# LSTM step: placement of the cell-tanh result and the split of the recurrent matmuls on the tensor engine

A Trainium2 kernel in raw Bass, reviewed for correctness before it was run.

## The reference

~~~python
import numpy as np
import jax
import jax.numpy as jnp
def _softmax(x, axis=-1):
    return jax.nn.softmax(x, axis=axis)
def _gelu(x):
    return jax.nn.gelu(x, approximate=True)
def _silu(x):
    return jax.nn.silu(x)
def _sigmoid(x):
    return jax.nn.sigmoid(x)
def _layernorm(x, axis=-1, eps=1e-05):
    m = jnp.mean(x, axis=axis, keepdims=True)
    v = jnp.var(x, axis=axis, keepdims=True)
    return (x - m) / jnp.sqrt(v + eps)
def _scatter_add(tgt, idx, src, axis=0):
    return tgt.at[idx].add(src)
def _segment_sum(src, seg, n):
    return jax.ops.segment_sum(src, seg, n)
kernel_name = 'mk_cond_resid_d1_seqx_r4_355262'
def setup_inputs(seed: int=0):
    np.random.seed(seed)
    _w = jnp.asarray
    def _rec_inputs():
        import jax
        import jax.numpy as jnp
        _rk = jax.random.key(seed)
        x = -0.000125 + 0.9999 * jax.random.normal(jax.random.fold_in(_rk, 1), (8, 512, 256), jnp.float32)
        _lenS = 512 - jax.random.randint(jax.random.fold_in(_rk, 7), (8,), 0, max(1, 512 // 4) + 1, jnp.int32)
        _lenS2 = 512 - jax.random.randint(jax.random.fold_in(_rk, 8), (8,), 0, max(1, 512 // 4) + 1, jnp.int32)
        cond_1024 = -0.00493535 + 1.00056 * jax.random.normal(jax.random.fold_in(_rk, 11), (8, 256), jnp.float32)
        return (x, cond_1024)
    x, cond_1024 = _rec_inputs()
    def _L0_cond_setup():
        import jax, jax.numpy as jnp
        import numpy as np
        import math
        N, T, D, H = (64, 128, 256, 256)
        def lstm_forward(x, h0, Wx, Wh, b):
            Hd = h0.shape[1]
            xW = jnp.einsum('ntd,dg->ntg', x, Wx) + b
            c0 = jnp.zeros_like(h0)
            def step(carry, xw_t):
                prev_h, prev_c = carry
                a = xw_t + prev_h @ Wh
                i = jax.nn.sigmoid(a[:, :Hd])
                f = jax.nn.sigmoid(a[:, Hd:2 * Hd])
                o = jax.nn.sigmoid(a[:, 2 * Hd:3 * Hd])
                g = jnp.tanh(a[:, 3 * Hd:])
                next_c = f * prev_c + i * g
                next_h = o * jnp.tanh(next_c)
                return ((next_h, next_c), next_h)
            (_, _), hs = jax.lax.scan(step, (h0, c0), jnp.swapaxes(xW, 0, 1))
            return jnp.swapaxes(hs, 0, 1)
        key = jax.random.key(seed)
        k1, k2, k3, k4 = jax.random.split(key, 4)
        x = jax.random.normal(k1, (N, T, D), dtype=jnp.float32)
        h0 = jax.random.normal(k2, (N, H), dtype=jnp.float32)
        Wx = jax.random.normal(k3, (D, 4 * H), dtype=jnp.float32) / math.sqrt(D)
        Wh = jax.random.normal(k4, (H, 4 * H), dtype=jnp.float32) / math.sqrt(H)
        b = jnp.zeros((4 * H,), dtype=jnp.float32)
        return {'x': x, 'h0': h0, 'Wx': Wx, 'Wh': Wh, 'b': b}
    _L0_cond_all = _L0_cond_setup()
    _L0_cond_in = {k: v for k, v in _L0_cond_all.items() if k in ('Wx', 'Wh', 'b')}
    del _L0_cond_all
    return {'x': x, 'cond_1024': cond_1024, 'L0_cond_Wx': _L0_cond_in['Wx'], 'L0_cond_Wh': _L0_cond_in['Wh'], 'L0_cond_b': _L0_cond_in['b']}
def reference(x, cond_1024, L0_cond_Wx, L0_cond_Wh, L0_cond_b):
    import jax
    import jax.numpy as jnp
    def _L0_cond_ref(x, h0, Wx, Wh, b):
        import jax, jax.numpy as jnp
        import numpy as np
        import math
        N, T, D, H = (64, 128, 256, 256)
        def lstm_forward(x, h0, Wx, Wh, b):
            Hd = h0.shape[1]
            xW = jnp.einsum('ntd,dg->ntg', x, Wx) + b
            c0 = jnp.zeros_like(h0)
            def step(carry, xw_t):
                prev_h, prev_c = carry
                a = xw_t + prev_h @ Wh
                i = jax.nn.sigmoid(a[:, :Hd])
                f = jax.nn.sigmoid(a[:, Hd:2 * Hd])
                o = jax.nn.sigmoid(a[:, 2 * Hd:3 * Hd])
                g = jnp.tanh(a[:, 3 * Hd:])
                next_c = f * prev_c + i * g
                next_h = o * jnp.tanh(next_c)
                return ((next_h, next_c), next_h)
            (_, _), hs = jax.lax.scan(step, (h0, c0), jnp.swapaxes(xW, 0, 1))
            return jnp.swapaxes(hs, 0, 1)
        return lstm_forward(x, h0, Wx, Wh, b)
    x = x + _L0_cond_ref(x, cond_1024, L0_cond_Wx, L0_cond_Wh, L0_cond_b)
    return x
_drawn_inputs = setup_inputs
def setup_inputs(seed=0):
    import zlib
    import numpy as np
    out = dict(_drawn_inputs(seed))
    spreads = {'L0_cond_b': (0.0, 0.1)}
    factors = {}
    for name, (base, spread) in spreads.items():
        noise = np.random.default_rng([zlib.crc32(name.encode()), seed]).standard_normal(out[name].shape)
        drawn = base * np.exp(spread * noise) if base else spread * noise
        out[name] = jnp.asarray(drawn.astype(out[name].dtype))
    for name, factor in factors.items():
        out[name] = (out[name] * factor).astype(out[name].dtype)
    return out
~~~

## The kernel before

This version passed the check below.

~~~python
import concourse.bass as bass
from concourse import mybir
from contextlib import ExitStack
def lstm_residual(nc, x, h0, Wx, Wh, b, out):
    fp32 = mybir.dt.float32
    bf16 = mybir.dt.bfloat16
    ALU = mybir.AluOpType
    ACT = mybir.ActivationFunctionType
    AX = mybir.AxisListType
    N, T, D = x.shape
    HID = h0.shape[1]
    P = 128
    KD = D // P
    C = HID // P
    G = 4
    REF_GATE = [3, 1, 0, 2]
    PARTS = 3
    TS = 16
    COLS = TS * N
    HALVES = 2
    STEPS = TS * HALVES
    TURNS = T // STEPS
    GROUPS = T // TS
    TILES = C * G
    PIECES = 2
    PS = TS // PIECES
    EARLY = 2
    ctx = ExitStack()
    with ctx:
        def sb(name, shape, dt=fp32):
            return ctx.enter_context(nc.sbuf_tensor(name, shape, dt))
        def ps(name, shape, dt=fp32):
            return ctx.enter_context(nc.psum_tensor(name, shape, dt))
        def sem(name):
            return ctx.enter_context(nc.semaphore(name))
        wx = sb("wx", [P, KD, G * HID])
        wh = sb("wh", [P, C, G * HID])
        wh_rest = sb("wh_rest", [P, C, G * HID])
        wh_part = [sb(f"wh_part{p}", [P, C, G * HID], bf16) for p in range(PARTS)]
        bias_raw = sb("bias_raw", [P, TILES])
        bias = sb("bias", [P, TILES])
        ident = sb("ident", [P, P])
        ident_bf = sb("ident_bf", [P, P], bf16)
        x_rows = [sb(f"x_rows{h}", [COLS, D]) for h in range(HALVES)]
        xT = [sb(f"xT{h}", [P, KD, COLS]) for h in range(HALVES)]
        XZ = [sb(f"XZ{h}", [P, PARTS * TILES * COLS]) for h in range(HALVES)]
        h0_rows = sb("h0_rows", [N, HID])
        H = [sb(f"H{h}", [P, C * PARTS * COLS]) for h in range(HALVES)]
        H0 = sb("H_init", [P, C * PARTS * N])
        halves = sb("halves", [P, C, PS * N])
        h_half = [sb(f"h_half{p}", [P, C, PS * N]) for p in range(PIECES)]
        yT = sb("yT", [P, C, COLS])
        y_rows = sb("y_rows", [COLS, D])
        X = [[sb(f"X{p}{c}", [P, 1 + G, N]) for c in range(C)] for p in range(2)]
        FI = [sb(f"FI{c}", [P, 2, N]) for c in range(C)]
        tanh_c = [sb(f"tanh_c{c}", [P, N]) for c in range(C)]
        Z = [[ps(f"Z{p}{c}", [P, 512]) for c in range(C)] for p in range(2)]
        XP = [ps(f"XP{p}", [P, 512]) for p in range(2)]
        xT_ps = ps("xT_ps", [P, 512])
        y_ps = ps("y_ps", [P, 512])
        wx_in = sem("wx_in")
        wh_in = sem("wh_in")
        bias_in = sem("bias_in")
        h0_in = sem("h0_in")
        x_in = [sem(f"x_in{h}") for h in range(HALVES)]
        consts_made = sem("consts_made")
        ident_bf_made = sem("ident_bf_made")
        bias_made = sem("bias_made")
        wh_split = sem("wh_split")
        h0_T = sem("h0_T")
        h0_copied = sem("h0_copied")
        H0_split = sem("H0_split")
        xT_made = sem("xT_made")
        xT_copied = sem("xT_copied")
        xp_made = sem("xp_made")
        xp_copied = sem("xp_copied")
        xz_rest = sem("xz_rest")
        z_done = [sem(f"z_done{c}") for c in range(C)]
        summed = [sem(f"summed{c}") for c in range(C)]
        gates_done = [sem(f"gates_done{c}") for c in range(C)]
        fi_done = [sem(f"fi_done{c}") for c in range(C)]
        S_done = [sem(f"S_done{c}") for c in range(C)]
        tanh_done = [sem(f"tanh_done{c}") for c in range(C)]
        H_done = [sem(f"H_done{c}") for c in range(C)]
        rest_done = [sem(f"rest_done{c}") for c in range(C)]
        state_done = [sem(f"state_done{c}") for c in range(C)]
        half_done = sem("half_done")
        yT_done = sem("yT_done")
        y_made = sem("y_made")
        y_copied = sem("y_copied")
        y_out = sem("y_out")
        H_val = [t[:, :].rearrange("q (c p t n) -> q c p t n", c=C, p=PARTS, t=TS) for t in H]
        H_up = [t[:, :].bitcast(bf16).rearrange("q (c p t n u) -> q c p t n u", c=C, p=PARTS, t=TS, u=2) for t in H]
        H0_val = H0[:, :].rearrange("q (p c n) -> q p c n", c=C, p=PARTS)
        H0_up = H0[:, :].bitcast(bf16).rearrange("q (p c n u) -> q p c n u", c=C, p=PARTS, u=2)
        XZ_val = [t[:, :].rearrange("q (p j t) -> q p j t", p=PARTS, j=TILES) for t in XZ]
        XZ_up = [t[:, :].bitcast(bf16).rearrange("q (p j t u) -> q p j t u", p=PARTS, j=TILES, u=2) for t in XZ]
        def gate_w(w, k, g, c):
            at = REF_GATE[g] * HID + c * P
            return w[:, k, at:at + P]
        MMS = TILES * KD
        def proj_step(m):
            return 1 + m * 12 // MMS
        block = ctx.enter_context(nc.Block())
        def turns(eng, body):
            body(0, True, False)
            with eng.Fori(1, TURNS - 1) as i:
                body(i, False, False)
            body(TURNS - 1, False, True)
        @block.sync
        def _(sp):
            def load_x(i, half):
                t0 = i * STEPS + half * TS
                src = x[:, bass.ds(t0, TS), :].rearrange("n t d -> t n d")
                sp.dma_start(x_rows[half][:, :], src).then_inc(x_in[half], 16)
            def store_y(t0):
                dst = out[:, bass.ds(t0, TS), :].rearrange("n t d -> t n d")
                sp.dma_start(dst, y_rows[:, :]).then_inc(y_out, 16)
            sp.dma_start(h0_rows[:, :], h0).then_inc(h0_in, 16)
            load_x(0, 0)
            sp.dma_start(wx[:, :, :], Wx.rearrange("(k p) n -> p k n", p=P)).then_inc(wx_in, 16)
            for g in range(G):
                for c in range(C):
                    at = REF_GATE[g] * HID + c * P
                    j = c * G + g
                    sp.dma_start(bias_raw[:, j:j + 1], b[at:at + P].rearrange("(p a) -> p a", a=1)).then_inc(bias_in, 16)
            load_x(0, 1)
            def body(i, first, last):
                for half in range(HALVES):
                    g = i * HALVES + half
                    if not last:
                        sp.wait_ge(xT_made, g + 1)
                        load_x(i + 1, half)
                    if not (first and half == 0):
                        sp.wait_ge(y_copied, g)
                        store_y(i * STEPS + half * TS - TS)
            turns(sp, body)
            sp.wait_ge(y_copied, GROUPS)
            store_y(T - TS)
            sp.wait_ge(y_out, 16 * GROUPS)
        @block.gpsimd
        def _(pool):
            nc.gpsimd.memset(ident[:, :], 0.0).then_inc(consts_made, 1)
            nc.gpsimd.memset(halves[:, :, :], 0.5).then_inc(consts_made, 1)
            pool.wait_ge(consts_made, 2)
            nc.gpsimd.affine_select(out=ident[:, :], in_=ident[:, :], compare_op=ALU.not_equal, fill=1.0, base=0,
                                    pattern=[[-1, P]], channel_multiplier=1).then_inc(consts_made, 1)
            def split_xz(g, half, j0, j1):
                lot = j0 // (j1 - j0)
                lots = TILES // (j1 - j0)
                pool.wait_ge(xp_copied, g * TILES + j1)
                for p in range(1, PARTS):
                    if p > 1:
                        pool.wait_ge(xz_rest, (g * lots + lot) * (PARTS - 1) + p - 1)
                    nc.gpsimd.tensor_tensor(XZ_val[half][:, p, j0:j1, :], XZ_val[half][:, p - 1, j0:j1, :],
                                            XZ_up[half][:, p - 1, j0:j1, :, 1], ALU.subtract).then_inc(xz_rest, 1)
            def residual(g, half, piece):
                done = g * TS + (piece + 1) * PS
                for c in range(C):
                    pool.wait_ge(H_done[c], done)
                if not (isinstance(g, int) and g == 0):
                    pool.wait_ge(y_made, g)
                pool.wait_ge(xT_copied, g + 1)
                s0, s1 = piece * PS, (piece + 1) * PS
                nc.gpsimd.tensor_tensor(h_half[piece][:, :, :], H_val[half][:, :, 0, s0:s1, :].rearrange("q c t n -> q c (t n)"),
                                        halves[:, :, :], ALU.mult).then_inc(half_done, 1)
                pool.wait_ge(half_done, g * PIECES + piece + 1)
                nc.gpsimd.tensor_tensor(yT[:, :, s0 * N:s1 * N], h_half[piece][:, :, :], xT[half][:, :, s0 * N:s1 * N],
                                        ALU.add).then_inc(yT_done, 1)
            for j in range(0, TILES, 2):
                split_xz(0, 0, j, j + 2)
            def body(i, first, last):
                for half in range(HALVES):
                    g = i * HALVES + half
                    more = not (last and half == 1)
                    if not (first and half == 0):
                        residual(g - 1, 1 - half, 1)
                    for j in range(0, TILES // 2, 2):
                        if more:
                            split_xz(g + 1, 1 - half, j, j + 2)
                    residual(g, half, 0)
                    for j in range(TILES // 2, TILES, 2):
                        if more:
                            split_xz(g + 1, 1 - half, j, j + 2)
            turns(pool, body)
            residual(GROUPS - 1, 1, 1)
        @block.scalar
        def _(act):
            act.dma_start(wh[:, :, :], Wh.rearrange("(k p) n -> p k n", p=P)).then_inc(wh_in, 16)
            def copy_xT(g, half):
                act.wait_ge(xT_made, g + 1)
                if not isinstance(g, int) or g >= 2:
                    act.wait_ge(yT_done, (g - 1) * PIECES)
                nc.scalar.activation(xT[half][:, :, :].rearrange("p k c -> p (k c)"), xT_ps[:, 0:KD * COLS],
                                     ACT.Copy).then_inc(xT_copied, 1)
            def copy_xp(g, half, j):
                act.wait_ge(xp_made, g * TILES + j + 1)
                nc.scalar.activation(XZ_val[half][:, 0, j, :], XP[j % 2][:, 0:COLS], ACT.Identity,
                                     bias=bias[:, j:j + 1], scale=1.0 if j % G == 0 else 0.5).then_inc(xp_copied, 1)
            def copy_y(g):
                act.wait_ge(y_made, g + 1)
                if not (isinstance(g, int) and g == 0):
                    act.wait_ge(y_out, 16 * g)
                nc.scalar.activation(y_rows[:, :], y_ps[:, 0:D], ACT.Copy).then_inc(y_copied, 1)
            act.wait_ge(h0_T, 1)
            nc.scalar.activation(H0[:, 0:C * N], y_ps[:, 0:C * N], ACT.Copy, scale=2.0).then_inc(h0_copied, 1)
            copy_xT(0, 0)
            act.wait_ge(bias_made, 2)
            for j in range(TILES):
                copy_xp(0, 0, j)
            def step(t, s):
                par = s % 2
                for c in range(C):
                    act.wait_ge(summed[c], t + 1)
                    nc.scalar.activation(X[par][c][:, 1:1 + G, :].rearrange("q g n -> q (g n)"),
                                         Z[par][c][:, PARTS * G * N:(PARTS + 1) * G * N],
                                         ACT.Tanh).then_inc(gates_done[c], 1)
                for c in range(C):
                    act.wait_ge(S_done[c], t + 2)
                    nc.scalar.activation(tanh_c[c][:, :], X[1 - par][c][:, 0, :], ACT.Tanh,
                                         scale=0.5).then_inc(tanh_done[c], 1)
            def body(i, first, last):
                for half in range(HALVES):
                    g = i * HALVES + half
                    more = not (last and half == 1)
                    for s in range(TS):
                        step(i * STEPS + half * TS + s, s)
                        if s == 0 and more:
                            copy_xT(g + 1, 1 - half)
                        if s == 2 and not (first and half == 0):
                            copy_y(g - 1)
                        for j in range(TILES):
                            if more and proj_step(KD * j + KD - 1) + 1 == s:
                                copy_xp(g + 1, 1 - half, j)
            turns(act, body)
            copy_y(GROUPS - 1)
        @block.vector
        def _(dve):
            for c in range(C):
                nc.vector.memset(X[0][c][:, 0, :], 0.0).then_inc(S_done[c], 1)
            dve.wait_ge(consts_made, 3)
            nc.vector.tensor_copy(ident_bf[:, :], ident[:, :]).then_inc(ident_bf_made, 1)
            dve.wait_ge(bias_in, 16 * TILES)
            nc.vector.tensor_scalar(bias[:, :], bias_raw[:, :], 0.5, None, ALU.mult).then_inc(bias_made, 1)
            dve.wait_ge(bias_made, 1)
            nc.vector.tensor_copy(bias[:, 0:TILES:G], bias_raw[:, 0:TILES:G]).then_inc(bias_made, 1)
            dve.wait_ge(wh_in, 16)
            sig = slice(0, 3 * HID)
            tan = slice(3 * HID, 4 * HID)
            nc.vector.tensor_scalar(wh[:, :, sig], wh[:, :, sig], 0.25, None, ALU.mult).then_inc(wh_split, 1)
            nc.vector.tensor_scalar(wh[:, :, tan], wh[:, :, tan], 0.5, None, ALU.mult).then_inc(wh_split, 1)
            dve.wait_ge(wh_split, 2)
            nc.vector.tensor_copy(wh_part[0][:, :, :], wh[:, :, :]).then_inc(wh_split, 1)
            dve.wait_ge(wh_split, 3)
            nc.vector.tensor_tensor(wh_rest[:, :, :], wh[:, :, :], wh_part[0][:, :, :],
                                    ALU.subtract).then_inc(wh_split, 1)
            dve.wait_ge(wh_split, 4)
            nc.vector.tensor_copy(wh_part[1][:, :, :], wh_rest[:, :, :]).then_inc(wh_split, 1)
            dve.wait_ge(wh_split, 5)
            nc.vector.tensor_tensor(wh_part[2][:, :, :], wh_rest[:, :, :], wh_part[1][:, :, :],
                                    ALU.subtract).then_inc(wh_split, 1)
            dve.wait_ge(h0_copied, 1)
            for p in range(1, PARTS):
                if p > 1:
                    dve.wait_ge(H0_split, p - 1)
                nc.vector.tensor_tensor(H0_val[:, p, :, :], H0_val[:, p - 1, :, :], H0_up[:, p - 1, :, :, 1],
                                        ALU.subtract).then_inc(H0_split, 1)
            def add_parts(t, s, c):
                z = Z[s % 2][c]
                dve.wait_ge(z_done[c], t + 1)
                nc.vector.tensor_reduce(z[:, PARTS * G * N:(PARTS + 1) * G * N],
                                        z[:, 0:PARTS * G * N].rearrange("q (p m) -> q m p", p=PARTS),
                                        axis=AX.X, op=ALU.add).then_inc(summed[c], 1)
            def products(t, s, c):
                now = X[s % 2][c]
                dve.wait_ge(gates_done[c], t + 1)
                nc.vector.scalar_tensor_tensor(out=FI[c][:, :, :], in0=now[:, 2:4, :], scalar=1.0,
                                               in1=now[:, 0:2, :], op0=ALU.add, op1=ALU.mult).then_inc(fi_done[c], 1)
            def cell(t, s, c):
                dve.wait_ge(fi_done[c], t + 1)
                nc.vector.scalar_tensor_tensor(out=X[1 - s % 2][c][:, 0, :], in0=FI[c][:, 0, :], scalar=0.5,
                                               in1=FI[c][:, 1, :], op0=ALU.mult, op1=ALU.add).then_inc(S_done[c], 1)
            def state(t, half, s, c):
                dve.wait_ge(tanh_done[c], t + 1)
                nc.vector.scalar_tensor_tensor(out=H_val[half][:, c, 0, s, :], in0=X[s % 2][c][:, 4, :], scalar=1.0,
                                               in1=tanh_c[c][:, :], op0=ALU.add, op1=ALU.mult).then_inc(H_done[c], 1)
            def rest(t, half, s, c, p, before, after):
                dve.wait_ge(before, t + 1)
                nc.vector.tensor_tensor(H_val[half][:, c, p + 1, s, :], H_val[half][:, c, p, s, :],
                                        H_up[half][:, c, p, s, :, 1], ALU.subtract).then_inc(after, 1)
            def step(t, half, s):
                add_parts(t, s, 0)
                products(t, s, 0)
                add_parts(t, s, 1)
                cell(t, s, 0)
                products(t, s, 1)
                state(t, half, s, 0)
                cell(t, s, 1)
                rest(t, half, s, 0, 0, H_done[0], rest_done[0])
                rest(t, half, s, 0, 1, rest_done[0], state_done[0])
                state(t, half, s, 1)
                rest(t, half, s, 1, 0, H_done[1], rest_done[1])
                rest(t, half, s, 1, 1, rest_done[1], state_done[1])
            def body(i, first, last):
                for half in range(HALVES):
                    if not first:
                        dve.wait_ge(half_done, (i * HALVES + half - 1) * PIECES)
                    for s in range(TS):
                        step(i * STEPS + half * TS + s, half, s)
            turns(dve, body)
        @block.tensor
        def _(pe):
            def transpose_x(g, half, i):
                pe.wait_ge(x_in[half], 16 * (i + 1))
                if not (isinstance(g, int) and g == 0):
                    pe.wait_ge(xT_copied, g)
                for k in range(KD):
                    last = nc.tensor.transpose(xT_ps[:, k * COLS:(k + 1) * COLS], x_rows[half][:, k * P:(k + 1) * P],
                                               ident[:, :])
                last.then_inc(xT_made, 1)
            def project(g, half, m):
                j, k = divmod(m, KD)
                if m == 0:
                    pe.wait_ge(xT_copied, g + 1)
                if k == 0 and not (isinstance(g, int) and g == 0 and j < 2):
                    pe.wait_ge(xp_copied, g * TILES + j - 1)
                mm = nc.tensor.matmul(XP[j % 2][:, 0:COLS], gate_w(wx, k, j % G, j // G), xT[half][:, k, :],
                                      start=k == 0, stop=k == KD - 1)
                if k == KD - 1:
                    mm.then_inc(xp_made, 1)
            def transpose_y(g):
                pe.wait_ge(yT_done, (g + 1) * PIECES)
                if not (isinstance(g, int) and g == 0):
                    pe.wait_ge(y_copied, g)
                for c in range(C):
                    last = nc.tensor.transpose(y_ps[:, c * P:(c + 1) * P], yT[:, c, :], ident[:, :])
                last.then_inc(y_made, 1)
            def open_step(g, half, s):
                if s == 0:
                    pe.wait_ge(xz_rest, (g + 1) * (TILES // 2) * (PARTS - 1))
                for c in range(C):
                    nc.tensor.matmul(Z[s % 2][c][:, 0:PARTS * G * N], ident_bf[:, :],
                                     XZ_up[half][:, :, c * G:(c + 1) * G, s * N:(s + 1) * N, 1],
                                     start=True, stop=False, skip_group_check=True)
            def recur(half, s, k, c, gates, moving, last_k):
                z = Z[s % 2][c][:, 0:PARTS * G * N].rearrange("q (p g n) -> q p g n", p=PARTS, g=G)
                for g in gates:
                    for part in wh_part:
                        mm = nc.tensor.matmul(z[:, :, g, :], gate_w(part, k, g, c), moving, start=False, stop=last_k,
                                              skip_group_check=True)
                if last_k:
                    mm.then_inc(z_done[c], 1)
            pe.wait_ge(consts_made, 3)
            pe.wait_ge(h0_in, 16)
            for c in range(C):
                mm = nc.tensor.transpose(y_ps[:, c * N:(c + 1) * N], h0_rows[:, c * P:(c + 1) * P], ident[0:N, 0:N])
            mm.then_inc(h0_T, 1)
            transpose_x(0, 0, 0)
            pe.wait_ge(wx_in, 16)
            for m in range(MMS):
                project(0, 0, m)
            pe.wait_ge(ident_bf_made, 1)
            open_step(0, 0, 0)
            pe.wait_ge(wh_split, 6)
            def body(i, first, last):
                for half in range(HALVES):
                    g = i * HALVES + half
                    more = not (last and half == 1)
                    for s in range(TS):
                        t = i * STEPS + half * TS + s
                        start = first and half == 0 and s == 0
                        if start:
                            moving = [H0_up[:, :, k, :, 1] for k in range(C)]
                        elif s == 0:
                            moving = [H_up[1 - half][:, k, :, TS - 1, :, 1] for k in range(C)]
                        else:
                            moving = [H_up[half][:, k, :, s - 1, :, 1] for k in range(C)]
                        if start:
                            pe.wait_ge(H0_split, PARTS - 1)
                        else:
                            pe.wait_ge(state_done[0], t)
                        recur(half, s, 0, 0, range(G), moving[0], False)
                        recur(half, s, 0, 1, range(EARLY), moving[0], False)
                        if not start:
                            pe.wait_ge(state_done[1], t)
                        recur(half, s, 1, 0, range(G), moving[1], True)
                        recur(half, s, 0, 1, range(EARLY, G), moving[0], False)
                        recur(half, s, 1, 1, range(G), moving[1], True)
                        if s < TS - 1:
                            open_step(g, half, s + 1)
                        elif more:
                            open_step(g + 1, 1 - half, 0)
                        if s == 0 and more:
                            transpose_x(g + 1, 1 - half, i + half)
                        if s == 1 and not (first and half == 0):
                            transpose_y(g - 1)
                        for m in range(MMS):
                            if more and proj_step(m) == s:
                                project(g + 1, 1 - half, m)
            turns(pe, body)
            transpose_y(GROUPS - 1)
_INS = ["x", "cond_1024", "L0_cond_Wx", "L0_cond_Wh", "L0_cond_b"]
_OUT = ((8, 512, 256), "float32")
def kernel(**inputs):
    import numpy as _np
    import concourse.bacc as _bacc
    from concourse import mybir as _mybir
    from concourse.bass_utils import run_bass_kernel_spmd as _run
    nc = _bacc.Bacc("TRN2", target_bir_lowering=False, num_devices=1)
    arrays, args = {}, []
    for name in _INS:
        a = _np.ascontiguousarray(inputs[name])
        arrays[f"in_{name}"] = a
        args.append(nc.dram_tensor(f"in_{name}", a.shape, _mybir.dt.from_np(a.dtype), kind="ExternalInput").ap())
    args.append(nc.dram_tensor("out_0", _OUT[0], _mybir.dt.from_np(_np.dtype(_OUT[1])), kind="ExternalOutput").ap())
    lstm_residual(nc, *args)
    r = _run(nc, [arrays], core_ids=[0])
    return r.results[0]["out_0"]
~~~

## The change

The change shortens the per-step chain of the LSTM. ScalarE now writes tanh of the cell state into spare columns of the step's own PSUM bank, `Z[par][c][:, TANH_C]`, and VectorE reads it there for the hidden state, so the SBUF tiles `tanh_c` go away. The recurrent matmuls are counted in single weight loads instead of whole gates, so that `EARLY = 7` of the twelve k=0 loads of the second output chunk can run before TensorE waits for the second half of the previous hidden state.

~~~diff
--- before.py
+++ after.py
@@ -23,9 +23,10 @@
     GROUPS = T // TS
     TILES = C * G
     PIECES = 2
     PS = TS // PIECES
-    EARLY = 2
+    LOADS = G * PARTS
+    EARLY = 7
     ctx = ExitStack()
     with ctx:
         def sb(name, shape, dt=fp32):
             return ctx.enter_context(nc.sbuf_tensor(name, shape, dt))
@@ -52,13 +53,14 @@
         yT = sb("yT", [P, C, COLS])
         y_rows = sb("y_rows", [COLS, D])
         X = [[sb(f"X{p}{c}", [P, 1 + G, N]) for c in range(C)] for p in range(2)]
         FI = [sb(f"FI{c}", [P, 2, N]) for c in range(C)]
-        tanh_c = [sb(f"tanh_c{c}", [P, N]) for c in range(C)]
         Z = [[ps(f"Z{p}{c}", [P, 512]) for c in range(C)] for p in range(2)]
         XP = [ps(f"XP{p}", [P, 512]) for p in range(2)]
         xT_ps = ps("xT_ps", [P, 512])
         y_ps = ps("y_ps", [P, 512])
+        SUMS = slice(PARTS * G * N, (PARTS + 1) * G * N)
+        TANH_C = slice(SUMS.stop, SUMS.stop + N)
         wx_in = sem("wx_in")
         wh_in = sem("wh_in")
         bias_in = sem("bias_in")
         h0_in = sem("h0_in")
@@ -212,13 +214,13 @@
                 par = s % 2
                 for c in range(C):
                     act.wait_ge(summed[c], t + 1)
                     nc.scalar.activation(X[par][c][:, 1:1 + G, :].rearrange("q g n -> q (g n)"),
-                                         Z[par][c][:, PARTS * G * N:(PARTS + 1) * G * N],
+                                         Z[par][c][:, SUMS],
                                          ACT.Tanh).then_inc(gates_done[c], 1)
                 for c in range(C):
                     act.wait_ge(S_done[c], t + 2)
-                    nc.scalar.activation(tanh_c[c][:, :], X[1 - par][c][:, 0, :], ACT.Tanh,
+                    nc.scalar.activation(Z[par][c][:, TANH_C], X[1 - par][c][:, 0, :], ACT.Tanh,
                                          scale=0.5).then_inc(tanh_done[c], 1)
             def body(i, first, last):
                 for half in range(HALVES):
                     g = i * HALVES + half
@@ -267,9 +269,9 @@
                                         ALU.subtract).then_inc(H0_split, 1)
             def add_parts(t, s, c):
                 z = Z[s % 2][c]
                 dve.wait_ge(z_done[c], t + 1)
-                nc.vector.tensor_reduce(z[:, PARTS * G * N:(PARTS + 1) * G * N],
+                nc.vector.tensor_reduce(z[:, SUMS],
                                         z[:, 0:PARTS * G * N].rearrange("q (p m) -> q m p", p=PARTS),
                                         axis=AX.X, op=ALU.add).then_inc(summed[c], 1)
             def products(t, s, c):
                 now = X[s % 2][c]
@@ -282,9 +284,9 @@
                                                in1=FI[c][:, 1, :], op0=ALU.mult, op1=ALU.add).then_inc(S_done[c], 1)
             def state(t, half, s, c):
                 dve.wait_ge(tanh_done[c], t + 1)
                 nc.vector.scalar_tensor_tensor(out=H_val[half][:, c, 0, s, :], in0=X[s % 2][c][:, 4, :], scalar=1.0,
-                                               in1=tanh_c[c][:, :], op0=ALU.add, op1=ALU.mult).then_inc(H_done[c], 1)
+                                               in1=Z[s % 2][c][:, TANH_C], op0=ALU.add, op1=ALU.mult).then_inc(H_done[c], 1)
             def rest(t, half, s, c, p, before, after):
                 dve.wait_ge(before, t + 1)
                 nc.vector.tensor_tensor(H_val[half][:, c, p + 1, s, :], H_val[half][:, c, p, s, :],
                                         H_up[half][:, c, p, s, :, 1], ALU.subtract).then_inc(after, 1)
@@ -341,14 +343,14 @@
                 for c in range(C):
                     nc.tensor.matmul(Z[s % 2][c][:, 0:PARTS * G * N], ident_bf[:, :],
                                      XZ_up[half][:, :, c * G:(c + 1) * G, s * N:(s + 1) * N, 1],
                                      start=True, stop=False, skip_group_check=True)
-            def recur(half, s, k, c, gates, moving, last_k):
+            def recur(s, k, c, first, end, moving, last_k):
                 z = Z[s % 2][c][:, 0:PARTS * G * N].rearrange("q (p g n) -> q p g n", p=PARTS, g=G)
-                for g in gates:
-                    for part in wh_part:
-                        mm = nc.tensor.matmul(z[:, :, g, :], gate_w(part, k, g, c), moving, start=False, stop=last_k,
-                                              skip_group_check=True)
+                for n in range(first, end):
+                    g, part = divmod(n, PARTS)
+                    mm = nc.tensor.matmul(z[:, :, g, :], gate_w(wh_part[part], k, g, c), moving, start=False,
+                                          stop=last_k, skip_group_check=True)
                 if last_k:
                     mm.then_inc(z_done[c], 1)
             pe.wait_ge(consts_made, 3)
             pe.wait_ge(h0_in, 16)
@@ -378,15 +380,15 @@
                         if start:
                             pe.wait_ge(H0_split, PARTS - 1)
                         else:
                             pe.wait_ge(state_done[0], t)
-                        recur(half, s, 0, 0, range(G), moving[0], False)
-                        recur(half, s, 0, 1, range(EARLY), moving[0], False)
+                        recur(s, 0, 0, 0, LOADS, moving[0], False)
+                        recur(s, 0, 1, 0, EARLY, moving[0], False)
                         if not start:
                             pe.wait_ge(state_done[1], t)
-                        recur(half, s, 1, 0, range(G), moving[1], True)
-                        recur(half, s, 0, 1, range(EARLY, G), moving[0], False)
-                        recur(half, s, 1, 1, range(G), moving[1], True)
+                        recur(s, 1, 0, 0, LOADS, moving[1], True)
+                        recur(s, 0, 1, EARLY, LOADS, moving[0], False)
+                        recur(s, 1, 1, 0, LOADS, moving[1], True)
                         if s < TS - 1:
                             open_step(g, half, s + 1)
                         elif more:
                             open_step(g + 1, 1 - half, 0)
~~~

## The check

The check is the build for the chip, then a run in the instruction-level simulator with its race detector on. The run must end, and the outputs must be finite and agree with the reference within bounds. The ways it can end:

A. it passes
B. a data race: two accesses to the same memory (SBUF, PSUM or DRAM) that nothing orders, a PSUM bank conflict among them
C. a semaphore race: a wait that different increments can meet, or an increment or clear that is not ordered with a wait and can change what the wait sees
D. deadlock or hang: instructions wait on each other for ever, whether the build finds the cycle, the simulator stops, or the run times out
E. NaN or inf turns up in an output or on the way
F. wrong values: finite, but they differ from the reference by more than the check allows
G. a read of memory that was never written or still holds another tile's data, or an access out of bounds
H. the build refuses the kernel: no space, an operand or instruction that the hardware rules do not allow, or a check of the builder such as low-precision accumulation
I. the chip stops the program with an error

## The review, before the run

**Layout.** `PARTS * G * N` is 3·4·8 = 96. Matmul sums take columns 0–95, `SUMS` 96–127 and `TANH_C` 128–135 of a 512-column fp32 bank. Nothing overlaps and nothing is out of bounds. The four Z, two XP, `xT_ps` and `y_ps` still make eight banks.

**Least trusted place: the Z banks, which gain two accesses per step.** The Trainium skill's PSUM page says that two engines touching one bank and quadrant together collide even at different columns, so order is needed per bank. For `Z[t%2][c]`:

1. PE opens and accumulates. The last matmul of `recur(s, 1, c, …, True)` increments `z_done[c]`.
2. `add_parts` waits `z_done[c]` at t+1, reads 0–95, writes `SUMS` and increments `summed[c]`.
3. ScalarE waits `summed[c]`, reads `SUMS` and increments `gates_done[c]`. `products` and `cell` follow in SBUF.
4. ScalarE waits `S_done[c]` at t+2 and writes `TANH_C`. The initial memset gives one increment and each `cell` one more, so t+2 means that the cell of step t is done. The gates read and `add_parts` are then long finished.
5. `state` waits `tanh_done[c]` at t+1 and reads `TANH_C`.
6. PE reopens the bank for t+2 from inside step t+1, after `pe.wait_ge(state_done[0], t)` and `pe.wait_ge(state_done[1], t)` with that step's t, that is t+1. `state_done[c]` is incremented by the second `rest`, which is chained through `rest_done[c]` and `H_done[c]` to the `state` that read `TANH_C`. The reopen therefore follows the new read and the new write for both chunks.

Step 0 skips the `state_done` waits. It opens `Z[1]`, which nobody has used. TS = 16 is even, so s%2 equals t%2 across halves and turns.

**Overlap inside a step.** While PE continues on `Z[par][1]` after `z_done[0]`, the other engines work on `Z[par][0]`, a different bank. At the start of step t+1, PE may write the t+1 banks while `state(t, …, 1)` still reads `Z[t%2][1]`. Those have the other parity. ScalarE's tanh for chunk 1 and VectorE's `state` for chunk 0 use separate banks.

**Written bits.** `open_step` with `start=True` clears bits over the bank, not data. No matmul writes 128–135, and each step writes `TANH_C` before reading it, so there is no stale or unwritten read. `SUMS` already lives in the same bank on the same terms.

**Operand rules.** ScalarE writes fp32 to PSUM at an aligned address, which is legal. `state` takes `in0` from SBUF and `in1` from PSUM. The skill's PSUM page allows VectorE one PSUM tensor input, and this instruction has exactly one. The shapes are [128, 8] on both inputs and the output.

**Matmul split.** `LOADS` is 12, and `divmod(n, PARTS)` gives gate-major, part-minor order as before. Chunk 1, k=0 runs loads 0–6 (gates 0, 1 and part 0 of gate 2) and then 7–11. These ranges cover each load once.

The early loads use `moving[0]`, which `state_done[0]` or `H0_split` guards. They write `Z[par][1]`, opened one step earlier. Both k=1 calls run 0 to `LOADS`, so `mm.then_inc(z_done[c], 1)` still fires once per chunk and step. Moving one load earlier leaves the accumulation order within that bank unchanged.

**Semaphores and deadlock.** No wait or increment was added or dropped. Engine program order is unchanged except that one matmul now precedes the `state_done[1]` wait, and it does not depend on that wait.

**Leftovers.** The old `tanh_c` had one writer and one reader, and both were changed. All three `recur` calls use the new signature. `G` and `PARTS` are defined before `LOADS`, and `wh_part[part]` indexes a list of three.

**Numerics.** The tanh result is fp32 in either memory, so values do not change.

Chances: A 94%, B 2%, C 0.5%, D 0.5%, E 0.5%, F 0.5%, G 0.5%, H 1%, I 0.5%.

Forecast: A

## The result

The version passed the check.

## Which parts matter

Each of these was run through the same check:

- the change without its part at lines 345 to 388 (from `def recur(half, s, k, c, gates, moving, last_k):`) of the kernel before: was refused by the build ("IndexError: index 4 for dimension 2 is out of range [0, 4) for [128, 3, 4, 8]. Note bass does not support negative indexing. /   line 402, in _: turns(pe, body) /   line 108, in turns: body(0, True, False)")

## Why

The full version passed, so the orderings below come from the code and the pass agrees with them. Only one part was left out in a run.

**The Z banks.** `Z[s % 2][c]` now has two more accesses per step than before: ScalarE's write of `TANH_C` and VectorE's read of it.
- In step t, PE's last matmul increments `z_done[c]`. `add_parts` waits for it and increments `summed[c]`. ScalarE reads `SUMS` after `act.wait_ge(summed[c], t + 1)`.
- ScalarE writes `TANH_C` only after `act.wait_ge(S_done[c], t + 2)`. One increment comes from the initial memset and one from each `cell`, so step t's `cell` is done, and with it `add_parts` and the gates.
- `state` reads after `dve.wait_ge(tanh_done[c], t + 1)`.
- PE reopens the bank for t+2 in the code of step t+1, behind `pe.wait_ge(state_done[0], t)` and `pe.wait_ge(state_done[1], t)`, which there have the value t+1. `state_done[c]` comes after `rest_done[c]`, `H_done[c]` and so after `state`.

The existing hand-back of the hidden state therefore also hands back the bank. Had the result gone to `Z[1 - par][c]`, the write in step t could have met PE's `open_step` for t+1, which no wait orders against it (not run).

**Columns and bits.** The matmuls own columns 0–95, `SUMS` owns 96–127 and `TANH_C` 128–135. `start=True` clears the bank's written bits and leaves the data in columns 96–135 alone, and each step writes `TANH_C` before reading it. A start of `SUMS.start` in place of `SUMS.stop` would have put tanh over the first gate sums, which the gates have already read by then, so by the waits above the values would still hold (not run).

**Operands.** `state` has `in0` in SBUF, `X[s % 2][c][:, 4, :]`, and only `in1` in PSUM. The Trainium skill's page "PSUM — Partial Sum Buffer" allows VectorE one PSUM tensor input and says that a second is read as zeros.

**The split of the recurrent matmuls.** `EARLY` changed its unit: 2 gates, which are 6 loads, became 7 single loads of `LOADS = 12`.
- Loads 0–6 and then 7–11 cover chunk 1, k=0 once. `divmod(n, PARTS)` keeps the old order.
- Of the hidden state, the extra early load needs only `moving[0]`, which `state_done[0]` or `H0_split` guards, so it may precede the wait on `state_done[1]`.
- Both k=1 calls stay whole, so `z_done[c]` rises once per chunk and step. Splitting a k=1 call with `last_k` true in both halves would have raised it twice and let `add_parts` start early (not run).

**The left-out part decides the unit.** With the old `recur` and its calls but the new constants, the build stopped with "index 4 for dimension 2 is out of range [0, 4) for [128, 3, 4, 8]". In that version `range(EARLY)` is `range(7)` over gates, and gate 4 is outside the view `z`. The constant, the loop in `recur` and its five calls must change together.

**Not settled.** No run separates the PSUM placement of tanh from the new split, so neither is shown to be needed. No timing is shown, so whether 7 is the best count, or the PSUM placement is faster, is open.

## On a chip

By the skill's PSUM page, two engines on one bank and quadrant at once make the run end with status 1004 on a chip, and colliding reads return wrong data. The waits in the code exclude this for the Z banks and the simulator found none, but no chip run is shown, and neither is any gain in time.

## The review in hindsight

The review forecast A and was right. The deciding step was to follow the Z bank round a full cycle, ending in "The reopen therefore follows the new read and the new write for both chunks", with the wait values counted at step t+1. It also kept to the bank as the unit of conflict, where checking only that the columns are disjoint would not have been enough.

It closed the other half by counting loads: 0–6 and 7–11 cover twelve once, and both k=1 calls still give one `z_done` increment. It said that all three `recur` calls use the new signature; there are five, and all five do. It did not spell out that `EARLY` now counts loads where it counted gates, which is the coupling the left-out part exposed with its index error; in the whole change that coupling is kept, so the forecast did not suffer.

## What to carry to other kernels

When a result moves into spare columns of a PSUM bank in use, trace the whole bank's cycle: the new write and read must lie between the last matmul and the wait that lets TensorE reopen it, and be ordered against each other and every other engine's access to the bank, because collisions are judged by bank and quadrant. Check also that a VectorE instruction that now reads PSUM has no second PSUM tensor input. When a constant changes its unit, as from gates to single loads, check every loop and call that uses it; here the new value with the old loop ran past the four gates and the build refused it.
